# A change to a kernel

A Trainium2 kernel in Tile. Each change is traced through the code before it is run; then its result is given, and at the end why.

## The inputs

From the reference program:

~~~python
kernel_name = 'mk_adj_resnorm_d2_adj_128_c1771d'
def setup_inputs(seed: int = 0):
    np.random.seed(seed)
    _w = jnp.asarray
    def _rec_inputs():
        import jax
        import jax.numpy as jnp
        _gk = jax.random.key(seed)
        x = -0.0005207 + 1.001 * jax.random.normal(jax.random.fold_in(_gk, 1), (8, 2048, 128), jnp.float32)
        _a = jax.random.bernoulli(jax.random.fold_in(_gk, 2), 0.00195312, (2048, 2048))
        _a = jnp.logical_or(_a, jnp.swapaxes(_a, -1, -2))
        _a = jnp.logical_or(_a, jnp.eye(2048, dtype=bool))
        _af = _a.astype(jnp.float32)
        _af = _af * jax.random.uniform(jax.random.fold_in(_gk, 3), (2048, 2048), jnp.float32, 0.05, 5.22011)
        adj = _af
        return x, adj
    x, adj = _rec_inputs()
    def _L0_gnn_setup():
        import jax, jax.numpy as jnp
        import numpy as np
        B, N, D, OUT = (8, 2048, 128, 128)
        key = jax.random.key(seed)
        k1, k2, k3, k4, k5, k6 = jax.random.split(key, 6)
        stdv = 1.0 / np.sqrt(OUT)
        inputs = jax.random.normal(k1, (B, N, D), dtype=jnp.float32)
        relation = jax.random.normal(k2, (N, N), dtype=jnp.float32)
        gl = 1.0 / np.sqrt(2 * D + 1)
        g_w = jax.random.uniform(k3, (2 * D + 1,), minval=-gl, maxval=gl, dtype=jnp.float32)
        g_b = jax.random.uniform(k4, (), minval=-gl, maxval=gl, dtype=jnp.float32)
        weight = jax.random.uniform(k5, (D, OUT), minval=-stdv, maxval=stdv, dtype=jnp.float32)
        bias = jax.random.uniform(k6, (OUT,), minval=-stdv, maxval=stdv, dtype=jnp.float32)
        return {'inputs': inputs, 'relation': relation, 'g_w': g_w, 'g_b': g_b, 'weight': weight, 'bias': bias}
    _L0_gnn_all = _L0_gnn_setup()
    _L0_gnn_in = {k: v for k, v in _L0_gnn_all.items() if k in ('g_w', 'g_b', 'weight', 'bias', )}
    del _L0_gnn_all
    def _L1_gnn_setup():
        import jax, jax.numpy as jnp
        import numpy as np
        B, N, F_IN, F_OUT, ORDERS = (32, 2048, 128, 128, 2)
        NUM_MATRICES = 2 * ORDERS + 1
        def _cheb_hops(x0, A, orders):
            hops = []
            x1 = jnp.einsum('bnf,nw->bwf', x0, A)
            hops.append(x1)
            xk_1, xk_2 = (x1, x0)
            for _ in range(2, orders + 1):
                x2 = 2.0 * jnp.einsum('bnf,nw->bwf', xk_1, A) - xk_2
                hops.append(x2)
                xk_1, xk_2 = (x2, xk_1)
            return hops
        key = jax.random.key(seed)
        k1, k2, k3, k4, k5 = jax.random.split(key, 5)
        X = jax.random.normal(k1, (B, N, F_IN), dtype=jnp.float32)
        A1 = jax.random.uniform(k2, (N, N), dtype=jnp.float32) * (2.0 / N)
        A2 = jax.random.uniform(k3, (N, N), dtype=jnp.float32) * (2.0 / N)
        stdv = 1.0 / np.sqrt(F_OUT)
        Theta1 = jax.random.uniform(k4, (F_IN * NUM_MATRICES, F_OUT), dtype=jnp.float32, minval=-stdv, maxval=stdv)
        bias = jax.random.uniform(k5, (F_OUT,), dtype=jnp.float32, minval=-stdv, maxval=stdv)
        return {'X': X, 'A1': A1, 'A2': A2, 'Theta1': Theta1, 'bias': bias}
    _L1_gnn_all = _L1_gnn_setup()
    _L1_gnn_in = {k: v for k, v in _L1_gnn_all.items() if k in ('Theta1', 'bias', )}
    del _L1_gnn_all
    return {
        "x": x,
        "adj": adj,
        "L0_gnn_g_w": _L0_gnn_in["g_w"],
        "L0_gnn_g_b": _L0_gnn_in["g_b"],
        "L0_gnn_weight": _L0_gnn_in["weight"],
        "L0_gnn_bias": _L0_gnn_in["bias"],
        "L1_gnn_Theta1": _L1_gnn_in["Theta1"],
        "L1_gnn_bias": _L1_gnn_in["bias"],
    }
~~~

## The kernel

This version passes the check below. Parts that the changes do not touch are left out, as marked.

~~~python
from contextlib import ExitStack
import concourse.bass as bass
import concourse.tile as tile
from concourse import mybir
from concourse.masks import make_identity
from concourse._compat import with_exitstack
F32 = mybir.dt.float32
I32 = mybir.dt.int32
AF = mybir.ActivationFunctionType
ALU = mybir.AluOpType
AX = mybir.AxisListType
EPS = 1e-5
@with_exitstack
def kernel_body(
    ctx: ExitStack,
    tc: tile.TileContext,
    x: bass.AP,
    adj: bass.AP,
    g_w: bass.AP,
    g_b: bass.AP,
    weight: bass.AP,
    bias0: bass.AP,
# ... lines 23 to 25 left out
):
    nc = tc.nc
    P = 128
    B, N, D = x.shape
    NC = N // P
    NG = NC // 4
    HB = B // 2
    BD = B * D
    TW = 32
    NT = N // TW
    NH = NT // 2
    LP, LF = NT, NT + NH
    NI = LF + NC
    CW = 3 * P
    ND = 4
    NG4 = 9
    seq = list(range(NG4, NC - 1)) + list(range(ND, NG4)) + [NC - 1]
    LAST = NC - 1
    first = seq[:2]
    PAD = 40000
    NX = N + B + 1
    assert D == P and B == 8 and NT == 64
    y0_d = nc.dram_tensor("y0_d", (NX, BD), F32).ap()
    rr_d = [
        nc.dram_tensor(f"rr_d{c}", (NX, 2, P), F32).ap() for c in range(ND, NC)
    ]
    u_d = nc.dram_tensor("u_d", (N, BD), F32).ap()
    y_d = nc.dram_tensor("y_d", (N, BD), F32).ap()
    xt_d = nc.dram_tensor("xt_d", (ND, P, BD), F32).ap()
    x1_d = nc.dram_tensor("x1_d", (N, BD), F32).ap()
    const = ctx.enter_context(tc.tile_pool(name="const", bufs=1))
    keep = ctx.enter_context(tc.tile_pool(name="keep", bufs=1))
    ypool = ctx.enter_context(tc.tile_pool(name="ypool", bufs=1))
    w4 = ctx.enter_context(tc.tile_pool(name="w4", bufs=5))
    trp = ctx.enter_context(tc.tile_pool(name="trp", bufs=3))
    small = ctx.enter_context(tc.tile_pool(name="small", bufs=2))
    p_acc = ctx.enter_context(tc.tile_pool(name="p_acc", bufs=1, space=bass.MemoryType.PSUM))
    p_tr = ctx.enter_context(tc.tile_pool(name="p_tr", bufs=2, space=bass.MemoryType.PSUM))
    p_sm = ctx.enter_context(tc.tile_pool(name="p_sm", bufs=2, space=bass.MemoryType.PSUM))
    rc2 = keep.tile([P, 4 * N], F32, name="rc")
    rct2 = keep.tile([P, 5 * BD], F32, name="rct")
    rc = rc2[:, 0:NC * CW].rearrange("p (c f) -> p c f", f=CW)
    rct = rct2[:, 0:(NC - ND) * CW].rearrange("p (c f) -> p c f", f=CW)
    idx = keep.tile([P, NI], I32, name="idx")
    idr = keep.tile([P, NI], I32, name="idr")
    has = keep.tile([P, NI], F32, name="has")
    over = keep.tile([1, 1], I32, name="over")
    Y = [ypool.tile([P, B, D], F32, name=f"Y{c}", tag=f"Y{c}") for c in range(NC)]
    stages = keep.tile([P, 4 * BD + 4 * TW], F32, name="stage")
    stage = [stages[:, n * BD:(n + 1) * BD] for n in range(4)]
    wide = [keep.tile([P, N], F32, name=f"wide{n}") for n in range(4)]
    bank = [p_acc.tile([P, HB, D], F32, name=f"acc{n}", tag=f"acc{n}") for n in range(4)]
    def rows4(name):
        return w4.tile([P, B, D], F32, name=name, tag="w4")
    def flat(t):
        return t.rearrange("p b f -> p (b f)")
    ident = const.tile([P, P], F32)
    make_identity(nc, ident)
    w_sb = const.tile([P, D], F32)
    nc.scalar.dma_start(out=w_sb, in_=weight)
    wr = const.tile([P, 1], F32)
    nc.scalar.dma_start(out=wr, in_=g_w[2 * D:2 * D + 1][None, :].to_broadcast([P, 1]))
    gb = const.tile([P, 1], F32)
    nc.scalar.dma_start(out=gb, in_=g_b[None, :].to_broadcast([P, 1]))
    wx = const.tile([P, D + 2], F32)
    with nc.allow_non_contiguous_dma(reason="two columns of 128 numbers"):
        nc.scalar.dma_start(out=wx[:, D:D + 2], in_=g_w[0:2 * D].rearrange("(t p) -> p t", p=P))
    b0row = const.tile([1, D], F32)
    nc.scalar.dma_start(out=b0row, in_=bias0[None, :])
    b1bc = const.tile([P, 1, D], F32)
    nc.scalar.dma_start(out=b1bc[:, 0, :], in_=bias1[None, :].to_broadcast([P, D]))
    th = const.tile([P, 5, D], F32)
# ... lines 98 to 103 left out
    epst = const.tile([P, 1], F32)
    nc.vector.memset(epst, EPS)
    e8 = const.tile([1, B + 1], F32)
    nc.vector.memset(e8, 0.0)
    nc.vector.memset(e8[:, B:B + 1], 1.0)
    ones = const.tile([P, P], F32)
    nc.vector.memset(ones, 1.0)
    sel = const.tile([P, 32], F32)
# ... lines 112 to 114 left out
    numi = const.tile([P, NC], I32)
    nc.gpsimd.iota(numi, pattern=[[P, NC]], base=1, channel_multiplier=1)
    num = const.tile([P, NC], F32)
# ... lines 118 to 132 left out
    si = const.tile([P, NC, B + 1], F32)
    nc.vector.memset(si, 1.0)
    flip = [0]
    def evict(dst, src, dve=None):
        flip[0] ^= 1
        if flip[0] if dve is None else dve:
            nc.vector.tensor_copy(dst, src)
        else:
            nc.scalar.copy(dst, src)
    def transpose4(srcs, name, t=None, dve=None, tie=None):
        pt = p_tr.tile([P, 4, P], F32, name=f"pt_{name}", tag="pt")
        for i, s in enumerate(srcs):
            mm = nc.tensor.transpose(pt[:, i, :], s, ident)
            if tie is not None:
                tie(mm)
        if t is None:
            t = trp.tile([P, 4, P], F32, name=f"tr_{name}", tag="tr")
        evict(t, pt, dve)
        return t
    def batches_t(src, name, dve=None):
        return [
            transpose4([src[:, h * HB + i, :] for i in range(4)], f"{name}_{h}", dve=dve)
            for h in range(2)
        ]
    def behind(ins, prev):
        tc.add_manual_dep(
            ins.ins, prev.ins.name,
            mybir.DependencyInfo(mybir.DependencyClass.NoSync, mybir.DependencyReason.DATA),
            reason="order",
        )
    def layernorm(z, name, pin=None):
        nb = z.shape[1]
        st = small.tile([P, B, 6], F32, name=f"st_{name}", tag="st")[:, 0:nb]
        for b in range(nb):
            head = nc.vector.bn_stats(st[:, b], z[:, b])
            if pin is not None:
                behind(head, pin)
        m0, m1, v0, v1, gap, var = [st[:, :, n] for n in (1, 4, 2, 5, 0, 3)]
        nc.vector.tensor_sub(gap, m0, m1)
        nc.vector.tensor_add(var, v0, v1)
        nc.vector.scalar_tensor_tensor(gap, gap, D / 4.0, gap, op0=ALU.mult, op1=ALU.mult)
        nc.vector.tensor_add(var, var, gap)
        nc.scalar.activation(v0, var, AF.Sqrt, bias=epst, scale=1.0 / D)
        nc.vector.tensor_add(m0, m0, m1)
        nc.vector.reciprocal(v1, v0)
        nc.vector.scalar_tensor_tensor(m1, m0, -0.5, v1, op0=ALU.mult, op1=ALU.mult)
        for b in range(nb):
            if b % 8 in (1, 4, 6):
                nc.scalar.activation(
                    z[:, b], z[:, b], AF.Identity, bias=m1[:, b:b + 1], scale=v1[:, b:b + 1]
                )
            else:
                nc.vector.tensor_scalar(
                    z[:, b], z[:, b], v1[:, b:b + 1], m1[:, b:b + 1], op0=ALU.mult, op1=ALU.add
                )
    def load_x(c, name, q, t=None):
        if t is None:
            t = rows4(f"{name}{c}")
        tc.keep_in_program_order(
            q.dma_start(out=t, in_=x[:, c * P:(c + 1) * P, :].rearrange("b p f -> p b f"))
        )
        return t
    def load_rows(c, a):
        tc.keep_in_program_order(nc.sync.dma_start(out=a, in_=adj[c * P:(c + 1) * P, :]))
        return a
    def by_chunk(t):
        return t.rearrange("p (c i) -> p c i", i=P)
    def transpose_rows(c, a, dve, at):
        for g in range(NG):
            transpose_group(c, a, at, g, dve)
        return at
    def transpose_group(c, a, at, g, dve=False):
        transpose4(
            [a[:, (4 * g + i) * P:(4 * g + i + 1) * P] for i in range(4)], f"a{c}_{g}",
            at[:, 4 * g:4 * g + 4, :], dve,
        )
    ams = [rc2[:, n * N:(n + 1) * N] for n in range(3)]
    ats = [by_chunk(rct2[:, n * N:(n + 1) * N]) for n in range(2)]
    s1 = rct2[:, 2 * N:2 * N + NC * 64].rearrange("p (c h m) -> p c h m", h=2, m=32)
    nc.vector.memset(s1, 0.0)
    nc.vector.memset(s1[:, :, :, 0:1], 1.0)
    pcs = [p_sm.tile([P, HB, D], F32, name=f"pcs{h}", tag="sm") for h in range(2)]
    def column_sums(c0, xs):
        for h in range(2):
            for j in range(4):
                tc.keep_in_program_order(nc.tensor.matmul(
                    pcs[h][32 * j:32 * j + 32], s1[:, c0 + j, h, :],
                    xs[c0 + j][:, h * HB:(h + 1) * HB, :],
                    start=(c0 == 0), stop=(c0 == NC - 4), skip_group_check=True,
                    tile_position=(0, 32 * j),
                ))
    mk2 = rc2[:, 3 * N:3 * N + NC * NT]
    mk = mk2.rearrange("p (c w) -> p c w", w=NT)
    mkt = stage[2].rearrange("p (c w) -> p c w", w=NT)
    nc.vector.memset(mkt[:, :, 0:4 * ND], 0.0)
    NA = 3
    first_at = {}
    stores = []
    def store_rt():
        for c, at in stores:
            tc.keep_in_program_order(nc.sync.dma_start(
                out=rr_d[c - ND][0:N, 0, :].rearrange("(j p) i -> p j i", p=P), in_=at
            ))
        stores.clear()
    def mask_rows(n, c):
        a = load_rows(c, ams[n % 3])
        if len(stores) == 2:
            c1, at1 = stores.pop()
            store_rt()
            stores.append((c1, at1))
        nc.vector.tensor_reduce(
            mk[:, c, :], a.rearrange("p (w f) -> p w f", f=TW), AX.X, ALU.max,
            apply_absolute_value=True,
        )
        if c < NA:
            first_at[c] = transpose_rows(c, a, False, by_chunk(wide[c]))
        if c >= ND:
            at = transpose_rows(c, a, False, ats[c % 2])
            nc.vector.tensor_reduce(
                mkt[:, :, 4 * c:4 * c + 4], at.rearrange("p j (t f) -> p j t f", f=TW), AX.X,
                ALU.max, apply_absolute_value=True,
            )
            stores.append((c, at))
    xs = {}
    xslot = [rows4(f"xs{n}") for n in range(4)]
# ... lines 258 to 260 left out
    def y_chunk(c):
        xs[c] = load_x(c, "x", nc.sync, xslot[c % 9])
        xt = batches_t(xs[c], f"x{c}", False)
        for b in range(0, B, 2):
            py = bank[2 + b // 2 % 2].rearrange("p b f -> p (b f)").rearrange(
                "p (i f) -> p i f", i=2
            )
            for i in range(2):
                nc.tensor.matmul(
                    py[:, i, 0:D + 2], xt[b // HB][:, (b + i) % HB, :], wx,
                    start=True, stop=True,
                )
            nc.scalar.copy(Y[c][:, b:b + 2, :], py[:, :, 0:D])
            nc.vector.tensor_scalar(
                s1[:, c, b // HB, 1 + b % HB:3 + b % HB], py[:, :, D], gb, None, op0=ALU.add
            )
            nc.scalar.copy(si[:, c, b:b + 2], py[:, :, D + 1])
        for h in range(2):
            nc.tensor.matmul(
                acc0[h], first_at[0][:, c, :], Y[c][:, h * HB:(h + 1) * HB, :],
                start=(c == 0), stop=False, skip_group_check=True,
            )
        if c % 4 == 3:
            column_sums(c - 3, xs)
    chunks = list(range(NA)) + list(range(ND, NC)) + list(range(NA, ND))
    for n, c in enumerate(chunks):
        mask_rows(n, c)
        if n == NA - 1:
            xw = wide[3].rearrange("p (n b f) -> p n b f", n=2, b=B)
            xslot += [xw[:, 0], xw[:, 1]]
        y_chunk(n)
    store_rt()
    def si_t(c):
        pst = p_tr.tile([B + 1, P], F32, name=f"pst{c}", tag="pt")
        nc.tensor.transpose(pst, si[:, c, :], ident)
        sit = small.tile([B + 1, P], F32, name=f"sit{c}", tag="sit")
        nc.scalar.copy(sit, pst)
        return sit
    par = [0]
    def acc_pair():
        par[0] ^= 1
        return bank[2 * par[0]:2 * par[0] + 2]
    def rank1(c, accs, sit):
        for h in range(2):
            nc.tensor.matmul(
                accs[h], sit, ub[:, h * HB:(h + 1) * HB, :],
                start=False, stop=True, skip_group_check=True,
            )
    def finish0(c, accs, xr, norm=True):
        for h in range(2):
            hs = slice(h * HB, (h + 1) * HB)
            nc.vector.tensor_add(xr[:, hs, :], accs[h], xr[:, hs, :])
        if norm:
            layernorm(xr, f"0_{c}")
        return xr
    def make_u(c, z, xt, u=None, tie=None, mid=None):
        for h in range(2):
            transpose4([z[:, h * HB + i, :] for i in range(4)], f"p{c}_{h}",
                       xt[:, h * HB:(h + 1) * HB, :], tie=tie)
        if mid is not None:
            mid()
        if c < ND:
            nc.scalar.dma_start(out=xt_d[c], in_=flat(xt))
        if u is None:
            u = rows4(f"u{c}")
        for h in range(2):
            pp = p_sm.tile([P, HB, D], F32, name=f"pp{c}_{h}", tag="sm")
            for i in range(HB):
                mm = nc.tensor.matmul(
                    pp[:, i, :], xt[:, h * HB + i, :], th[:, 0, :], start=True, stop=True
                )
                if tie is not None:
                    tie(mm)
            nc.scalar.copy(u[:, h * HB:(h + 1) * HB, :], pp)
        nc.scalar.dma_start(out=u_d[c * P:(c + 1) * P, :], in_=flat(u))
    def copy_r(n0, n1):
        for c in seq[n0:n1]:
            tc.keep_in_program_order(
                nc.sync.dma_start(out=rr_d[c - ND][0:N, 1, :], in_=adj[:, c * P:(c + 1) * P])
            )
    copy_r(0, 2)
    extra = rct2[:, 5 * BD - 4 * P:5 * BD - 4 * P + NI]
    nc.vector.memset(extra, 0.0)
    xq = extra[:, 4 * ND:LP]
    nc.vector.tensor_scalar(
        xq, col[:, 4 * ND:LP], -8.0, num[:, 0:1], op0=ALU.mult, op1=ALU.add
    )
    far = rct2[:, 5 * BD - 3 * P:5 * BD - 3 * P + NI]
    nc.vector.tensor_scalar(far[:, 4 * ND:LP], xq, float(B), None, op0=ALU.is_le)
    nc.vector.tensor_mul(xq, xq, far[:, 4 * ND:LP])
# ... lines 351 to 357 left out
    nc.vector.tensor_mul(extra, extra, far)
    wk = rc2[:, ND * CW:NC * CW]
    hit, two, alone = [
        wk[:, n * NC * NH:(n + 1) * NC * NH].rearrange("p (c w) -> p c w", w=NH) for n in range(3)
# ... lines 362 to 364 left out
            "p (c w) -> p c w", w=NT
        ) for n in range(2)
    ]
    half, halfn = [
        wide[0][:, n * NC * NH:(n + 1) * NC * NH].rearrange("p (c w) -> p c w", w=NH)
        for n in range(2)
    ]
    both = wide[0][:, 2 * NC * NH:2 * NC * NH + NC * NC].rearrange("p (c w) -> p c w", w=NC)
    enc = rc2[:, 3 * N:3 * N + NC * 96].rearrange("p (c w) -> p c w", w=96)
    cand = by_chunk(wide[1])
    lists = tmp[0]
    def pairs(t):
        return t.rearrange("p c (w t) -> p c w t", t=2)
    def rows_by(t, w):
        return num[:, :, None].to_broadcast([P, NC, w])
    nc.vector.tensor_max(mk, mk, mkt)
    nc.vector.tensor_scalar(mk, mk, 0.0, None, op0=ALU.is_gt)
    for t in range(4):
        nc.vector.memset(mk2[:, t::NT + 4], 0.0)
    nc.vector.memset(mk[:, LAST, 4 * first[0]:4 * first[0] + 8], 0.0)
    nc.vector.tensor_max(hit, pairs(mk)[:, :, :, 0], pairs(mk)[:, :, :, 1])
    nc.vector.tensor_mul(two, pairs(mk)[:, :, :, 0], pairs(mk)[:, :, :, 1])
# ... lines 387 to 395 left out
    def tile_ranks():
        for g in range(2):
            pr = p_tr.tile([P, NC // 2, NT], F32, name=f"pr{g}", tag="pt")
            cs = slice(g * NC // 2, (g + 1) * NC // 2)
            tc.keep_in_program_order(
                nc.tensor.matmul(pr, ut, one[:, cs, :], start=True, stop=True)
            )
            nc.vector.scalar_tensor_tensor(
                onen[:, cs, :], pr, 8.0, onen[:, cs, :], op0=ALU.is_le, op1=ALU.mult
            )
        nc.vector.tensor_add(hit, pairs(onen)[:, :, :, 0], pairs(onen)[:, :, :, 1])
        nc.vector.scalar_tensor_tensor(half, hit, 0.0, half, op0=ALU.is_equal, op1=ALU.mult)
    def tile_lists():
        for g in range(2):
            pm = p_tr.tile([P, 4, P], F32, name=f"pm{g}", tag="pt")
            for i in range(4):
                for k in range(2):
                    tc.keep_in_program_order(nc.tensor.matmul(
                        pm[64 * k:64 * k + 64, i, :], onen[:, NC // 2 * k + 4 * g + i, :], ident,
                        start=True, stop=True, skip_group_check=True, tile_position=(0, 64 * k),
                    ))
            for i in range(4):
                n = 4 * g + i
                nc.vector.max(lists[:, 8 * n:8 * n + 8], pm[:, i, :])
    def ranks(out, m):
        tc.keep_in_program_order(
            nc.tensor.matmul(out, lt, m, start=True, stop=False, skip_group_check=True)
        )
        for c in range(NC - 1):
            tc.keep_in_program_order(nc.tensor.matmul(
                out[:, c + 1:, :], ones,
                m[:, c, None, :].to_broadcast([P, NC - 1 - c, m.shape[2]]),
                start=False, stop=(c == NC - 2), skip_group_check=True,
            ))
    def split(rank, m, mn, lo, hi, most):
        nc.vector.tensor_mul(mn, m, rows_by(num, m.shape[2]))
        nc.vector.scalar_tensor_tensor(hi, rank, float(most), mn, op0=ALU.is_le, op1=ALU.mult)
        nc.vector.scalar_tensor_tensor(lo, rank, 64.0, mn, op0=ALU.is_le, op1=ALU.mult)
    def half_ranks():
        rank = p_tr.tile([P, NC, NH], F32, name="rank_h", tag="pt")
        ranks(rank, half)
        lo, hi = enc[:, :, 0:NH], enc[:, :, NH:2 * NH]
        split(rank, half, halfn, lo, hi, P - 1)
        nc.vector.scalar_tensor_tensor(half, hi, 0.0, half, op0=ALU.is_equal, op1=ALU.mult)
        nc.vector.tensor_sub(hi, hi, lo)
        for t in range(2):
            nc.vector.tensor_add(both, both, pairs(half)[:, :, :, t])
    miss = const.tile([P, NC], F32)
    def chunk_ranks():
        rank = p_tr.tile([P, NC, NC], F32, name="rank_c", tag="pt")
        ranks(rank, both)
        lo, hi = enc[:, :, 2 * NH:2 * NH + NC], enc[:, :, 2 * NH + NC:96]
        split(rank, both, halfn.rearrange("p c w -> p (c w)")[:, 0:NC * NC].rearrange(
            "p (c w) -> p c w", w=NC), lo, hi, P)
        nc.vector.tensor_sub(hi, hi, lo)
        nc.vector.tensor_reduce(miss, both.rearrange("p c w -> p w c"), AX.X, ALU.add)
    def candidates(g):
        pm = p_tr.tile([96, 4, P], F32, name=f"pc{g}", tag="pt")
        for i in range(4):
            tc.keep_in_program_order(
                nc.tensor.matmul(pm[:, i, :], enc[:, 4 * g + i, :], ident, start=True, stop=True)
            )
        evict(cand[0:96, 4 * g:4 * g + 4, :], pm, False)
    def list_round(r):
        top = lists[0:96, 64 + 8 * r:72 + 8 * r]
        part = cand[0:96].rearrange("p c n -> p (c n)")
        tc.keep_in_program_order(nc.vector.max(top, part))
        if r < 7:
            nc.vector.match_replace(part, top, part, 0.0)
    lq = const.tile([P, B * (B + 1)], F32)
    nc.vector.memset(lq, 0.0)
    ub = const.tile([B + 1, B, D], F32)
    def make_ub():
        lq3 = lq.rearrange("p (b m) -> p b m", b=B)
        cs4 = rows4("cs4")
        for h in range(2):
            nc.scalar.copy(cs4[:, h * HB:(h + 1) * HB, :], pcs[h])
        pcq = p_tr.tile([P, B, 2], F32, name="pcq", tag="pt")
        for b in range(B):
            nc.tensor.matmul(
                pcq[:, b, :], cs4[:, b, :], sel[:, 0:2 + b % HB:1 + b % HB], start=True, stop=True
            )
        nc.vector.tensor_copy(lq[:, 0:(B - 1) * (B + 2) + 1:B + 2], pcq[:, :, 0])
        nc.vector.tensor_copy(lq3[:, :, B], pcq[:, :, 1])
        for h in range(2):
            pu = p_sm.tile([B + 1, HB, D], F32, name=f"pu{h}", tag="sm")
            for i in range(HB):
                nc.tensor.matmul(pu[:, i, :], lq3[:, h * HB + i, :], w_sb, start=True, stop=False)
                nc.tensor.matmul(pu[:, i, :], e8, b0row, start=False, stop=True)
            nc.vector.tensor_copy(ub[:, h * HB:(h + 1) * HB, :], pu)
    def more_rows():
        tc.keep_in_program_order(nc.sync.dma_start(out=y0_d[N:, :], in_=flat(ub)))
        n = (NC - ND) * (B + 1)
        ps = p_tr.tile([P, P], F32, name="ps", tag="pt")
        nc.tensor.transpose(ps[0:n, :], si[:, ND:, :].rearrange("p c b -> p (c b)"), ident)
        t = rows4("sit_all")
        nc.vector.memset(t[:, 1, :], 0.0)
        nc.scalar.copy(t[0:n, 0, :], ps[0:n, :])
        for c in seq:
            tc.keep_in_program_order(nc.sync.dma_start(
                out=rr_d[c - ND][N:, :, :],
                in_=t[(B + 1) * (c - ND):(B + 1) * (c - ND + 1), 0:2, :],
            ))
    def lists_end(a, b, parts):
        pl = p_tr.tile([P, P], F32, name=f"pl{a}", tag="pt")
# ... lines 501 to 518 left out
    def tile_lists_end():
        return lists_end(0, LP, [(h, 0, lists[:, 0:64], 64 * h, NT) for h in range(2)])
    def chunk_lists_end():
        ls = lists[0:96, 64:128]
        lists_end(LP, NI, [
            (0, LP, ls, 0, NH), (1, LP, ls, NH, NH), (0, LF, ls, 2 * NH, NC),
            (1, LF, ls, 2 * NH + NC, NC),
        ])
        pn = p_tr.tile([1, NC], F32, name="pn", tag="pt")
        nc.tensor.matmul(pn, ones[:, 0:1], miss, start=True, stop=True)
        nc.vector.tensor_reduce(miss[0:1, 0:1], pn, AX.X, ALU.max)
        return nc.vector.tensor_scalar(
            over, miss[0:1, 0:1], float(P) + 0.5, None, op0=ALU.is_gt
        )
    order = []
    def gather(out, src, ids, n, rows):
        g = nc.gpsimd.indirect_dma_start(
            out=out, out_offset=None, in_=src,
            in_offset=bass.IndirectOffsetOnAxis(ap=ids[:, n:n + 1], axis=0),
            bounds_check=rows - 1, oob_is_err=False,
        )
        if order:
            behind(g, order[-1])
        order.append(g)
    adj128 = adj.rearrange("n (c f) -> (n c) f", f=P)
    turn = [0, 0, 0]
    def gather_r(c, q, m, st, n):
        gather(
            st[:, n * m * P:(n + 1) * m * P],
            rr_d[c - ND].rearrange("n m f -> n (m f)") if m == 2 else adj128,
            idx if m == 2 else idr,
            4 * c + n if q else (LP + 2 * c, LP + 2 * c + 1, LF + c)[n], NX if m == 2 else N * NC,
        )
    def keep_r(c, q, m, st):
        for o in range(m):
            out = rc[:, c] if o == m - 1 else rct[:, c - ND]
            n, w, o1, a = (4, TW, 0, 0) if q else (2, 2 * TW, P, LP)
            step = m * P + w
            tc.keep_in_program_order(nc.vector.tensor_mul(
                out[:, o1:o1 + P].rearrange("p (n f) -> p n f", n=n),
                st[:, 0:n * step].rearrange("p (n f) -> p n f", n=n)[:, :, o * P:o * P + w],
                has[:, a + n * c:a + n * c + n][:, :, None].to_broadcast([P, n, w]),
            ))
            if not q:
                tc.keep_in_program_order(nc.vector.tensor_scalar(
                    out[:, 2 * P:3 * P], st[:, (2 * m + o) * P:(2 * m + o + 1) * P],
                    has[:, LF + c:LF + c + 1], None, op0=ALU.mult,
                ))
    jobs = [
        (c, q, n) for cs in (seq, range(ND)) for q in (True, False) for c in cs
        for n in range(4 if q else 3)
    ]
    dense_jobs = 7 * ND
    waiting = []
    def gathers(count, mm=None):
        for _ in range(count):
            if not jobs:
                break
            c, q, n = jobs.pop(0)
            if n == 0:
                if len(waiting) == 3:
                    keep_r(*waiting.pop(0))
                waiting.append((
                    c, q, int(c >= ND) + 1,
                    stages[:, turn[1] % 4 * BD:turn[1] % 4 * BD + BD + 4 * TW],
                ))
                turn[1] += 1
            gather_r(*waiting[-1], n)
            if mm is not None:
                tc.add_manual_dep(
                    order[-1].ins, mm.ins.name,
                    mybir.DependencyInfo(
                        mybir.DependencyClass.Sync, mybir.DependencyReason.DATA
                    ), reason="pace",
                )
    G = [flat(y) for y in Y[:NG4]]
    got = {}
    def fetch_lists(i, src, c, count):
        gs = got.setdefault((i, c), [])
        ids = [4 * c + t for t in range(4)] + [LP + 2 * c, LP + 2 * c + 1, LF + c]
        if i and c in first:
            src = src[0:LAST * P]
        for n in ids[len(gs):count]:
            gs.append(G[turn[2] % NG4])
            turn[2] += 1
            gather(gs[-1], src, idx, n, src.shape[0])
        return gs
    def put(c):
        while any(job[0] == c for job in jobs):
            gathers(1)
        while any(w[0] == c for w in waiting):
            keep_r(*waiting.pop(0))
    def fetch(src, name, out=None):
        t = rows4(name) if out is None else out
        tc.keep_in_program_order(nc.sync.dma_start(out=flat(t), in_=src))
        return t
    spare = []
    for n in range(4):
        pair = wide[n].rearrange("p (n b f) -> p n b f", n=2, b=B)
        spare += [pair[:, 0], pair[:, 1]]
    spare += Y[NG4 + 3:]
    own_t = [rct2[:, n * BD:(n + 1) * BD].rearrange("p (b f) -> p b f", b=B) for n in range(5)]
    x1t = dict(zip(seq + list(range(ND)), spare + own_t[:ND]))
    hops = seq[:-1] + list(range(ND)) + seq[-1:]
    free = [rc2[:, 4 * N - n * BD:4 * N - (n - 1) * BD].rearrange("p (b f) -> p b f", b=B)
            for n in range(1, 3)]
    held = {(0, c): Y[c] for c in seq if c >= NG4}
    held |= {(1, c): t for c, t in zip(seq[-2:], free)}
    held |= {(2, c): t for c, t in zip(hops[-7:], [own_t[4], free[0]] + [
        st.rearrange("p (b f) -> p b f", b=B) for st in stage
    ] + [free[1]])}
    own = {}
    RD = 3
    def fetch_own(i, src, c):
        t = held.get((i, c))
        if t is None:
            t = fetch(src[c * P:(c + 1) * P, :], f"own{i}_{c}", Y[NG4 + turn[0] % 3])
            turn[0] += 1
        r = small.tile([P, P], F32, name=f"rd{i}_{c}", tag="rd", bufs=RD)
        tc.keep_in_program_order(nc.sync.dma_start(
            out=r, in_=rr_d[c - ND][c * P:(c + 1) * P, 0, :] if i == 0
            else adj[c * P:(c + 1) * P, c * P:(c + 1) * P],
        ))
        own[i, c] = t, r
    def fetch_block(i, c):
        r = small.tile([P, P], F32, name=f"rl{i}_{c}", tag="rd", bufs=RD)
        tc.keep_in_program_order(nc.sync.dma_start(
            out=r, in_=rr_d[c - ND][LAST * P:N, 0, :] if i == 0
            else adj[LAST * P:N, c * P:(c + 1) * P],
        ))
        return r
    with nc.allow_non_contiguous_dma(reason="512-byte rows of blocks"):
        pending, accs, xr = None, acc0, load_x(0, "xr", nc.sync)
        at1, ar2 = first_at[1], None
        for c in range(ND):
            if c + 1 < ND:
                if NA <= c + 2 < ND:
                    ar2 = load_rows(c + 2, wide[3])
                xr1 = load_x(c + 1, "xr", nc.sync)
            if c < 2:
                copy_r(2 + 5 * c, 7 + 5 * c)
            if 1 <= c <= 2:
                for n in range(8 * c - 8, 8 * c):
                    tc.keep_in_program_order(
                        nc.sync.dma_start(out=y0_d[n * P:(n + 1) * P, :], in_=flat(Y[n]))
                    )
            if c == 0:
                make_ub()
                more_rows()
                rank1(0, accs, si_t(0))
            else:
                z = finish0(c, accs, xr, c > 2)
            if c + 1 < ND:
                accs1, sit = acc_pair(), si_t(c + 1)
                at2 = first_at.get(c + 2)
                for j in range(NC):
                    if c == 0:
                        if j == 4:
                            tile_ranks()
                        if j == 7:
                            tile_lists()
                        if j == 10:
                            at = tile_lists_end()
                            half_ranks()
                        if j == 14:
                            chunk_ranks()
                            z = finish0(c, accs, xr, False)
                            layernorm(z, "0_0", at)
                    if c == 1 and j < 2:
                        candidates(2 * j)
                        candidates(2 * j + 1)
                    if c == 1 and (j > 1 and j % 2 == 0 or j == NC - 1):
                        list_round(j // 2 - (j < NC - 1))
                    if c == 2:
                        if j == 6:
                            at = chunk_lists_end()
                            layernorm(z1, "0_1", at)
                        if j == 9:
                            layernorm(z, "0_2", at)
                        if j == 8:
                            fetch_own(0, y0_d, seq[0])
                            late0 = fetch_block(0, seq[0])
                    if (c > 0 or j > 11) and not (c == 2 and j > 11):
                        gathers(1 if j % 4 == 3 else 2, mm)
                    if c == 2 and j > 11:
                        fetch_lists(0, y0_d, seq[0], 2 * j - 22)
                    if ar2 is not None and j % 2 == 0 and j >= 8:
                        if j == 8:
                            at2 = by_chunk(wide[0])
                        transpose_group(c + 2, ar2, at2, j // 2 - 4)
                    for h in range(2):
                        mm = nc.tensor.matmul(
                            accs1[h], at1[:, j, :], Y[j][:, h * HB:(h + 1) * HB, :],
                            start=(j == 0), stop=False, skip_group_check=True,
                        )
                rank1(c + 1, accs1, sit)
                if c == 1:
                    gathers(2, mm)
                if c == 2:
                    fetch_lists(0, y0_d, seq[1], NG4 - 7)
                at1, ar2, accs = at2, None, accs1
            if pending is not None:
                make_u(*pending)
            z1 = z
            pending, xr = (c, z, rows4(f"xt{c}")), xr1
    mms = []
    def in_order(mm):
        if mms:
            behind(mm, mms[-1])
        mms.append(mm)
    def block_rows(t, r, accs, start, stop):
        for h in range(2):
            in_order(nc.tensor.matmul(
                accs[h], r, t[:, h * HB:(h + 1) * HB, :], start=start, stop=stop,
                skip_group_check=True,
            ))
    def own_rows(i, c, accs, start):
        block_rows(*own.pop((i, c)), accs, start, False)
    def listed_rows(i, src, c, accs, between=None):
        r = rc[:, c] if i else rct[:, c - ND]
        for n, a in ((4, 0), (2, LP), (1, LF)):
            w, o = P // n, (0, P, 2 * P)[(a > 0) + (a == LF)]
            k = (0, 4, 6)[(a > 0) + (a == LF)]
            gs = fetch_lists(i, src, c, k + n)[k:]
            for h in range(2):
                for t in range(n):
                    in_order(nc.tensor.matmul(
                        accs[h][w * t:w * t + w], r[:, o + w * t:o + w * t + w],
                        gs[t][:, h * HB * D:(h + 1) * HB * D],
                        start=False, stop=(n == 1 and not (i and c in first)),
                        skip_group_check=True,
                        **({} if n == 1 else {"tile_position": (0, w * t)}),
                    ))
            if n == 2 and between is not None:
                between()
    with nc.allow_non_contiguous_dma(reason="512-byte rows of a diagonal block"):
        def begin0(c):
            accs = acc_pair()
            own_rows(0, c, accs, True)
            if c in first:
                block_rows(Y[LAST], late0, accs, False, False)
            begun[c] = accs
        begun = {}
        xr = load_x(seq[0], "xs", nc.sync)
        begin0(seq[0])
        for c, c1 in zip(seq, seq[1:] + [None]):
            if c1 is not None:
                fetch_own(0, y0_d, c1)
                if c1 in first:
                    late0 = fetch_block(0, c1)
                xr1 = load_x(c1, "xs", nc.sync)
                put(c)
                while any(job[0] == c1 for job in jobs):
                    gathers(1)
            else:
                put(c)
            accs = begun.pop(c)
            if c == LAST:
                listed_rows(0, y0_d, c, accs, lambda: make_u(*pending, tie=in_order))
            else:
                listed_rows(0, y0_d, c, accs)
                make_u(*pending, *[None] * (4 - len(pending)), in_order, lambda: begin0(c1))
            z = finish0(c, accs, xr)
            if c == LAST:
                gathers(dense_jobs // 2)
            pending, xr = (c, z, x1t[c], held.get((1, c))), xr1
        for c in hops[:2]:
            fetch_own(1, u_d, c)
        for c in range(ND):
            fetch(xt_d[c], f"xt_{c}", x1t[c])
        make_u(*pending, tie=in_order)
        def hop(i, src):
            def begin(n):
                c = hops[n]
                if (i, c) not in own:
                    fetch_own(i, src, c)
                accs = acc_pair() if n % 3 < 2 else [
                    p_sm.tile([P, HB, D], F32, name=f"acc{i}_{c}_{h}", tag="sm") for h in range(2)
                ]
                for h in range(2):
                    for b in range(HB):
                        in_order(nc.tensor.matmul(
                            accs[h][:, b, :], x1t[c][:, h * HB + b, :], th[:, i, :],
                            start=(b == 0), stop=False, skip_group_check=True,
                        ))
                own_rows(i, c, accs, False)
                return accs
            def end(c, accs):
                z = held.get((i + 1, c)) if i == 1 else None
                if z is None:
                    z = rows4(f"z{i}_{c}")
                for h in range(2):
# ... lines 811 to 814 left out
                    pt = p_tr.tile([P, HB, P], F32, name=f"pt_r{c}_{h}", tag="pt")
# ... lines 816 to 821 left out
                if i == 1:
                    nc.scalar.dma_start(out=y_d[c * P:(c + 1) * P, :], in_=flat(z))
                else:
                    layernorm(z, f"1_{c}")
                    nc.scalar.dma_start(
                        out=out[:, c * P:(c + 1) * P, :].rearrange("b p f -> p b f"), in_=z
                    )
            early = [begin(n) for n in range(3)]
            late = [fetch_block(i, c) for c in first]
            for n in range(2):
                listed_rows(i, src, hops[n], early[n])
            for n, c in enumerate(hops):
                if i == 1 and c == 0:
                    while waiting:
                        keep_r(*waiting.pop(0))
                if n < 2:
                    block_rows(held[i, LAST], late[n], early[n], False, True)
                else:
                    listed_rows(i, src, c, early[n])
                    if i == 1:
                        gathers(2)
                if 1 <= n < NC - 2:
                    early.append(begin(n + 2))
# ... lines 845 to 847 left out
    def blocks(name, src, c, tr):
        accs = acc_pair()
        for n in range(NC):
            rows = fetch(src[n * P:(n + 1) * P, :], f"{name}{c}_{n}")
            r = small.tile([P, P], F32, name=f"r{name}{c}_{n}", tag="rd", bufs=RD)
            i, j = (c, n) if tr else (n, c)
            nc.sync.dma_start(out=r, in_=adj[i * P:(i + 1) * P, j * P:(j + 1) * P])
            if tr:
                pr = p_tr.tile([P, P], F32, name=f"pr{c}_{n}", tag="pt")
                nc.tensor.transpose(pr, r, ident)
                nc.vector.tensor_copy(r, pr)
            for h in range(2):
                nc.tensor.matmul(
                    accs[h], r, rows[:, h * HB:(h + 1) * HB, :],
                    start=(n == 0), stop=False, skip_group_check=True,
                )
        return accs
    many = nc.values_load(over, min_val=0, max_val=1)
    with tc.If(many == 1), nc.allow_non_contiguous_dma(reason="512-byte rows of a block"):
        for c in range(NC):
            xr = load_x(c, "xd", nc.sync)
            accs = blocks("d0", y0_d, c, True)
            rank1(c, accs, si_t(c))
            z = finish0(c, accs, xr)
            nc.scalar.dma_start(out=x1_d[c * P:(c + 1) * P, :], in_=flat(z))
            make_u(c, z, rows4(f"xtd{c}"))
        for i, src in ((1, u_d), (2, y_d)):
            for c in range(NC):
                x1 = fetch(x1_d[c * P:(c + 1) * P, :], f"x1_{i}_{c}")
                xt = batches_t(x1, f"q{i}_{c}", True)
                accs = blocks(f"d{i}", src, c, False)
                for h in range(2):
                    for b in range(HB):
                        nc.tensor.matmul(
                            accs[h][:, b, :], xt[h][:, b, :], th[:, i, :],
                            start=False, stop=(b == HB - 1), skip_group_check=True,
                        )
                z = rows4(f"zd{i}_{c}")
# ... lines 886 to 901 left out
_INS = [
# ... lines 903 to 905 left out
_OUTS = [((8, 2048, 128), "float32")]
def kernel(**inputs):
# ... lines 908 to 914 left out
    for name in _INS:
        a = _np.atleast_1d(_np.ascontiguousarray(inputs[name]))
        arrays[f"in_{name}_dram"] = a
        args.append(nc.dram_tensor(f"in_{name}_dram", a.shape, _mybir.dt.from_np(a.dtype), kind="ExternalInput").ap())
    for i, (shape, dtype) in enumerate(_OUTS):
        dt = _mybir.dt.from_np(_np.dtype(dtype))
        args.append(nc.dram_tensor(f"out_{i}_dram", shape, dt, kind="ExternalOutput").ap())
# ... lines 922 to 927 left out
~~~

## The check

Each version is built for the chip and then run in the instruction-level simulator with its race detector on. The run must end, and the outputs must be finite and agree with the reference within bounds. A version can fail by a data race, a semaphore race, a deadlock, NaN or inf, wrong values, a read of memory that it has not written, or a refusal by the build. The simulator fills memory that was never written with NaN and refuses most reads of bytes that still belong to an earlier tile. Tile gives a tile its slot at its first write; tiles of one tag take their slots in the order in which the code first writes them, while other ready work may be reordered; a deadlock over slots is found when the kernel is built.

## Change 1, to the kernel above

~~~diff
--- before.py
+++ after.py
@@ -37,7 +37,7 @@
     LP, LF = NT, NT + NH
     NI = LF + NC
     CW = 3 * P
-    ND = 4
+    ND = 3
     NG4 = 9
     seq = list(range(NG4, NC - 1)) + list(range(ND, NG4)) + [NC - 1]
     LAST = NC - 1
@@ -225,7 +225,6 @@
     mk = mk2.rearrange("p (c w) -> p c w", w=NT)
     mkt = stage[2].rearrange("p (c w) -> p c w", w=NT)
     nc.vector.memset(mkt[:, :, 0:4 * ND], 0.0)
-    NA = 3
     first_at = {}
     stores = []
     def store_rt():
@@ -244,7 +243,7 @@
             mk[:, c, :], a.rearrange("p (w f) -> p w f", f=TW), AX.X, ALU.max,
             apply_absolute_value=True,
         )
-        if c < NA:
+        if c < ND:
             first_at[c] = transpose_rows(c, a, False, by_chunk(wide[c]))
         if c >= ND:
             at = transpose_rows(c, a, False, ats[c % 2])
@@ -282,10 +281,9 @@
             )
         if c % 4 == 3:
             column_sums(c - 3, xs)
-    chunks = list(range(NA)) + list(range(ND, NC)) + list(range(NA, ND))
-    for n, c in enumerate(chunks):
-        mask_rows(n, c)
-        if n == NA - 1:
+    for n in range(NC):
+        mask_rows(n, n)
+        if n == ND - 1:
             xw = wide[3].rearrange("p (n b f) -> p n b f", n=2, b=B)
             xslot += [xw[:, 0], xw[:, 1]]
         y_chunk(n)
@@ -371,7 +369,7 @@
     ]
     both = wide[0][:, 2 * NC * NH:2 * NC * NH + NC * NC].rearrange("p (c w) -> p c w", w=NC)
     enc = rc2[:, 3 * N:3 * N + NC * 96].rearrange("p (c w) -> p c w", w=96)
-    cand = by_chunk(wide[1])
+    cand = by_chunk(wide[3])
     lists = tmp[0]
     def pairs(t):
         return t.rearrange("p c (w t) -> p c w t", t=2)
@@ -564,10 +562,12 @@
                     out[:, 2 * P:3 * P], st[:, (2 * m + o) * P:(2 * m + o + 1) * P],
                     has[:, LF + c:LF + c + 1], None, op0=ALU.mult,
                 ))
-    jobs = [
-        (c, q, n) for cs in (seq, range(ND)) for q in (True, False) for c in cs
-        for n in range(4 if q else 3)
-    ]
+    ahead = 9
+    sets = [(c, True) for c in seq[:ahead]]
+    for n, c in enumerate(seq):
+        sets += [(c, False)] + [(c1, True) for c1 in seq[n + ahead:n + ahead + 1]]
+    sets += [(c, q) for q in (True, False) for c in range(ND)]
+    jobs = [(c, q, n) for c, q in sets for n in range(4 if q else 3)]
     dense_jobs = 7 * ND
     waiting = []
     def gathers(count, mm=None):
@@ -616,15 +616,15 @@
     for n in range(4):
         pair = wide[n].rearrange("p (n b f) -> p n b f", n=2, b=B)
         spare += [pair[:, 0], pair[:, 1]]
-    spare += Y[NG4 + 3:]
+    free = [rc2[:, 4 * N - n * BD:4 * N - (n - 1) * BD].rearrange("p (b f) -> p b f", b=B)
+            for n in range(1, 3)]
+    spare += Y[NG4 + 3:LAST] + [free[0], Y[LAST]]
     own_t = [rct2[:, n * BD:(n + 1) * BD].rearrange("p (b f) -> p b f", b=B) for n in range(5)]
     x1t = dict(zip(seq + list(range(ND)), spare + own_t[:ND]))
     hops = seq[:-1] + list(range(ND)) + seq[-1:]
-    free = [rc2[:, 4 * N - n * BD:4 * N - (n - 1) * BD].rearrange("p (b f) -> p b f", b=B)
-            for n in range(1, 3)]
     held = {(0, c): Y[c] for c in seq if c >= NG4}
-    held |= {(1, c): t for c, t in zip(seq[-2:], free)}
-    held |= {(2, c): t for c, t in zip(hops[-7:], [own_t[4], free[0]] + [
+    held[1, LAST] = free[1]
+    held |= {(2, c): t for c, t in zip(hops[-7:], own_t[ND:] + [
         st.rearrange("p (b f) -> p b f", b=B) for st in stage
     ] + [free[1]])}
     own = {}
@@ -649,77 +649,67 @@
         return r
     with nc.allow_non_contiguous_dma(reason="512-byte rows of blocks"):
         pending, accs, xr = None, acc0, load_x(0, "xr", nc.sync)
-        at1, ar2 = first_at[1], None
         for c in range(ND):
             if c + 1 < ND:
-                if NA <= c + 2 < ND:
-                    ar2 = load_rows(c + 2, wide[3])
                 xr1 = load_x(c + 1, "xr", nc.sync)
-            if c < 2:
-                copy_r(2 + 5 * c, 7 + 5 * c)
-            if 1 <= c <= 2:
-                for n in range(8 * c - 8, 8 * c):
-                    tc.keep_in_program_order(
-                        nc.sync.dma_start(out=y0_d[n * P:(n + 1) * P, :], in_=flat(Y[n]))
-                    )
             if c == 0:
+                copy_r(2, NC - ND)
+                tile_ranks()
                 make_ub()
                 more_rows()
                 rank1(0, accs, si_t(0))
             else:
-                z = finish0(c, accs, xr, c > 2)
+                z = finish0(c, accs, xr, c > 1)
+            if c == 1:
+                for n in range(NC):
+                    tc.keep_in_program_order(
+                        nc.sync.dma_start(out=y0_d[n * P:(n + 1) * P, :], in_=flat(Y[n]))
+                    )
             if c + 1 < ND:
-                accs1, sit = acc_pair(), si_t(c + 1)
-                at2 = first_at.get(c + 2)
+                accs1, sit, at1 = acc_pair(), si_t(c + 1), first_at[c + 1]
                 for j in range(NC):
                     if c == 0:
-                        if j == 4:
-                            tile_ranks()
-                        if j == 7:
+                        if j == 0:
                             tile_lists()
-                        if j == 10:
+                            z = finish0(c, accs, xr, False)
+                        if j == 3:
                             at = tile_lists_end()
                             half_ranks()
-                        if j == 14:
+                        if j == 6:
                             chunk_ranks()
-                            z = finish0(c, accs, xr, False)
+                        if j in (8, 9):
+                            candidates(2 * j - 16)
+                            candidates(2 * j - 15)
+                        if j == 10 or j == 13:
+                            list_round(j // 13)
+                        if j == 11:
                             layernorm(z, "0_0", at)
-                    if c == 1 and j < 2:
-                        candidates(2 * j)
-                        candidates(2 * j + 1)
-                    if c == 1 and (j > 1 and j % 2 == 0 or j == NC - 1):
-                        list_round(j // 2 - (j < NC - 1))
-                    if c == 2:
-                        if j == 6:
+                    else:
+                        if j % 2 == 0 and j < 12:
+                            list_round(j // 2 + 2)
+                        if j == 12:
                             at = chunk_lists_end()
-                            layernorm(z1, "0_1", at)
-                        if j == 9:
-                            layernorm(z, "0_2", at)
-                        if j == 8:
+                            layernorm(z, "0_1", at)
                             fetch_own(0, y0_d, seq[0])
                             late0 = fetch_block(0, seq[0])
-                    if (c > 0 or j > 11) and not (c == 2 and j > 11):
+                    if (c > 0 or j > 3) and not (c == 1 and j > 12):
                         gathers(1 if j % 4 == 3 else 2, mm)
-                    if c == 2 and j > 11:
-                        fetch_lists(0, y0_d, seq[0], 2 * j - 22)
-                    if ar2 is not None and j % 2 == 0 and j >= 8:
-                        if j == 8:
-                            at2 = by_chunk(wide[0])
-                        transpose_group(c + 2, ar2, at2, j // 2 - 4)
+                    if c == 1 and j > 12:
+                        fetch_lists(0, y0_d, seq[0], 2 * j - 24)
                     for h in range(2):
                         mm = nc.tensor.matmul(
                             accs1[h], at1[:, j, :], Y[j][:, h * HB:(h + 1) * HB, :],
                             start=(j == 0), stop=False, skip_group_check=True,
                         )
                 rank1(c + 1, accs1, sit)
-                if c == 1:
+                if c == 0:
                     gathers(2, mm)
-                if c == 2:
+                else:
+                    fetch_lists(0, y0_d, seq[0], 7)
                     fetch_lists(0, y0_d, seq[1], NG4 - 7)
-                at1, ar2, accs = at2, None, accs1
+                accs = accs1
             if pending is not None:
                 make_u(*pending)
-            z1 = z
             pending, xr = (c, z, rows4(f"xt{c}")), xr1
     mms = []
     def in_order(mm):
@@ -831,7 +821,7 @@
             for n in range(2):
                 listed_rows(i, src, hops[n], early[n])
             for n, c in enumerate(hops):
-                if i == 1 and c == 0:
+                if i == 1 and n == NC - 5:
                     while waiting:
                         keep_r(*waiting.pop(0))
                 if n < 2:
~~~

### Trace

1. The hunks, in the diff's order.
   - `ND` goes from 4 to 3. This touches `rr_d`, `xt_d`, the `rct` view, `seq`, `wk`, and the `4 * ND` offsets into `mkt` and `extra`.
   - `NA` is removed, and the dense transposes use `c < ND`.
   - The chunk loop becomes `mask_rows(n, n)`.
   - `cand` moves from `wide[1]` to `wide[3]`.
   - `jobs` is built from `sets` with `ahead = 9`, mixing tile sets (q True, 4 gathers) with chunk sets (q False, 3 gathers).
   - `free`, `spare`, and `held` are re-dealt.
   - The dense loop shrinks to three trips, with list building and gathers placed at new `j`.
   - The flush of `waiting` in hop 1 moves to `n == NC - 5`.

2. Sizes under `ND = 3`. `seq` is 9..14, 3..8, 15, which is 13 entries, and `rr_d` has 13 tensors. `rct` takes 13 * 384 = 4992 of 5120 columns. In `more_rows`, n = 13 * 9 = 117 partitions, under 128. `copy_r(0, 2)` and `copy_r(2, NC - ND)` cover `seq[0:13]`. The sizes fit.

3. Does `rct[:, 12]` (chunk 15, columns 4608..4992) hit `extra` (4608..4720) and `far` (4736..4848)? It does overlap. Its first writer is `keep_r` for (15, True), which comes after 36 + 3+4+3+4+3+4+3 = 60 earlier jobs. `chunk_lists_end` stands after 44 gathers (step 6). Any printed use of `extra` up to that call precedes the overwrite. Inside `lists_end` the use is left out.

4. Chunk loop and `cand`. Chunks 0..2 go to `wide[0..2]` through `by_chunk(wide[c])`. At n = 2, `wide[3]` joins `xslot`, so no dense transpose shares it. Chunk 3 now takes the `ats` branch, writing within `rct2[0:4096]`, while `s1` starts at 4096. `cand` in `wide[3]` is written at j = 8 and 9 of trip 0, after `y_chunk` is done with x there. `wide[1]` and `wide[2]` stay live as `first_at[1]` and `first_at[2]`, which the move respects.

5. The tile part of `idx`. `tile_lists_end()` at trip 0, j = 3 is `lists_end(0, LP, ...)`, covering columns 0..63 by its arguments. The first gather is at j = 4 (`j > 3`) and reads columns `4 * c + n`. By then `mm` exists from j = 0..3. Tile gathers follow their list in code order.

6. The chunk part of `idx`, columns 64..111, is the range of `lists_end(LP, NI, ...)` in `chunk_lists_end()`, called at trip 1, j = 12. How many gathers come before it in code? The count per trip is `1 if j % 4 == 3 else 2`.
   - Trip 0: j = 4..15 gives 7 + 7 + 7 = 21.
   - After that loop: `gathers(2, mm)` gives 23.
   - Trip 1: j = 0..11 gives 21 more, 44 in total.
   - At j = 12 the call to `chunk_lists_end` stands above `gathers`, so exactly 44 precede it.

7. Which jobs are those 44? `sets = [(c, True) for c in seq[:ahead]]` gives 9 sets, jobs 1..36. The loop then adds (9, False) as jobs 37..39, (6, True) as 40..43, and (10, False) from 44. So four chunk gathers are issued before the chunk lists exist: (9, False) n = 0, 1, 2 and (10, False) n = 0.
   Cross-check on the passing code: trip 0 issues 7, trip 1 issues 28 + 2, and trip 2 j = 0..5 issues 11, so 48 in all. Its tile jobs are 12 * 4 = 48, so its first chunk gather falls at or after `chunk_lists_end`. The method reproduces a working order there and a broken one here.

8. What do the four read? `gather_r` picks `(LP + 2 * c, LP + 2 * c + 1, LF + c)[n]` from `idx`, i.e. columns 82, 83, 105, and then 84. No printed line writes these earlier. Tile tracks dependences in program order, so the later list write is held behind these reads rather than ahead of them. No race arises; the gathers simply use the wrong indices. Job 37 is reached in trip 1: 23 + 14 = 37 by the end of j = 7, four trips early.

9. Does the bad index crash or pass? The gather carries `bounds_check=rows - 1, oob_is_err=False`, so an index above the bound is tolerated and its row is left alone. A float NaN pattern is likely far above 2056 as an index. The destination is set number 9, slot 9 % 4 = 1, which already holds finite rows of an earlier tile set. (10, False) is set 11, slot 3, also filled by sets 3 and 7. Stale finite rows remain. A simulator that refuses the unwritten index bytes would report that first; the printed lines do not settle it.

10. Do the wrong rows reach the result? `keep_r` for (9, False) runs in `put(9)`, before job 47, by which time `has` for the chunk lists is in place. It multiplies stale rows by correct masks into `rct[:, 6]` and `rc[:, 9]`. `listed_rows` then pairs those weights with rows fetched by `fetch_lists`, using the correct `idx`. All chunk-listed entries of chunk 9, and the first half-list of chunk 10, get wrong weights in every hop. Nothing regathers them, since `jobs.pop(0)` is final.

11. The buffers re-dealt. `spare` has 8 + 3 + 2 = 13 entries and `own_t[:3]` covers the dense chunks. `Y[LAST]` becomes x1t of chunk 15 only after its own product, because `make_u(*pending)` for it comes after the loop. `held` (2, ·) zips 2 + 4 + 1 = 7 buffers with chunks 6, 7, 8, 0, 1, 2, 15.

12. The flush at n = 11. `stage[0]` is first written as z of chunk 8, at n = 11, after the flush. The 21 dense jobs are spent 10 after `LAST`, and the remaining 11 by n = 7. No stage set is still pending there.

13. Early list fetches. At trip 1, j = 13..15, six gathers go to Y[0..5] while matmuls read Y[13..15]; the seventh and two more go to Y[6..8]. All come after `chunk_lists_end`, so their indices are right.

14. Weighing. The one certain fault is steps 6 to 8: four gathers ahead of the list they index, on every schedule. With out-of-range indices tolerated and finite stages behind them, the likely end is finite but wrong output. The rival is a refusal of the unwritten index read.

Verdict before the run: it gives wrong values (chance of passing: 5 in 100).

### Result

The version read memory that it had not written, or went out of bounds.

~~~text
RuntimeError: Attempt to read data for sbuf tensor idx_84 (id: 8) accessed memory that's uninitialized
~~~

## Trying a fix

Steps 6 and 7 found it: the message's idx_84 is the tile `idx`, read unwritten by chunk gathers ahead of `chunk_lists_end`. The trigger is `ahead = 9`. A repair must put 44 tile jobs first, thus eleven sets; 11 is the smallest lead and keeps the interleaving.

~~~diff
--- before.py
+++ after.py
@@ -563,5 +563,5 @@
                     has[:, LF + c:LF + c + 1], None, op0=ALU.mult,
                 ))
-    ahead = 9
+    ahead = 11
     sets = [(c, True) for c in seq[:ahead]]
     for n, c in enumerate(seq):
~~~

Eleven tile sets fill jobs 1 to 44, so job 45, the first chunk gather, falls at trip 1, j = 12, below `chunk_lists_end`. Before that call only sets 0 to 7 reach `keep_r`, one fewer than before, so `lists` and `extra` meet no new overwrite there. `put` still drains each chunk. The remaining risk is a second fault hidden behind the first, in the re-dealt buffers or the left-out lines. Chance of passing: 83 in 100.

The patched version passed the check.

The run confirms that `ahead = 11` clears the early read and that no further fault shows in the simulator; the patched version was not run on a chip. The patch cures the order. It gives up part of the interleaving: the tile sets of chunks 6 and 7 now precede chunk 9's chunk set. "A repair must put 44 tile jobs first" is too strong: issuing at most 36 gathers before the call would also serve.

## Why change 1 failed

The rule that decides the case is the check's own: a version can fail by a read of memory that it has not written, and the index operand of a gather counts as such a read. Before the change, twelve tile sets filled all 48 gathers issued ahead of `chunk_lists_end()`, which protected the same `gather_r`.

A chip would likely be harmed (not run): leftover bytes would serve as row numbers, and since `oob_is_err=False` and jobs are popped once, wrong weights would enter the products.

The trace in hindsight. Steps 6 to 8 reached the cause, and their job counts are correct; only "four trips early" in step 8 is wrong, since `j == 7` is five iterations of `j` before `j == 12`, in the same trip. Step 9 went wrong: "A simulator that refuses the unwritten index bytes would report that first; the printed lines do not settle it." The check's text does settle it, listing "a read of memory that it has not written" among the failures. The gather reads its index operand before any row is chosen, so `bounds_check` and `oob_is_err=False` never come into play. They govern the index value, not whether its bytes were written.

Step 14 then ranked the later, finite-but-wrong output above the earlier refusal. Step 10 gives the right outcome if the run continued, but the run stops before it. The cross-check in step 7 holds.

To carry over. When a change reorders a queue of gathers that is drained at fixed loop points, count the jobs issued before each index list is written. If one reads indices that nothing has written yet, forecast the unwritten read, because `oob_is_err=False` does not excuse it.
